# A change to a kernel

A Trainium2 kernel in Tile for eight cores. Each change is traced through the code before it is run; then its result is given, and at the end why.

## The inputs

From the reference program:

~~~python
kernel_name = 'mk_flamingo_gated_d1_seqx_r4_1e1a6c'
~~~

The reference program's inputs, by name, type and shape, before any split over the cores:

~~~text
x: bfloat16 [8, 256, 512]
ctx_2048: bfloat16 [8, 256, 512]
g_xattn: bfloat16 [1]
g_ffn: bfloat16 [1]
L0_xattn_theta_w: bfloat16 [128, 256]
L0_xattn_theta_b: bfloat16 [128]
L0_xattn_phi_w: bfloat16 [128, 256]
L0_xattn_phi_b: bfloat16 [128]
L0_xattn_g_w: bfloat16 [128, 256]
L0_xattn_g_b: bfloat16 [128]
L0_xattn_ln_gamma: bfloat16 [128, 512]
L0_xattn_ln_beta: bfloat16 [128, 512]
L0_xattn_out_w: bfloat16 [256, 128]
L0_xattn_out_b: bfloat16 [256]
L0_ffn_w1: bfloat16 [2048, 512]
L0_ffn_w2: bfloat16 [2048, 512]
L0_ffn_w3: bfloat16 [512, 2048]
~~~

## The kernel

This version passes the check below.

~~~python
from concourse import mybir
from concourse import bass
from concourse.kernels.custom_comms.operand import get_peer_info
from concourse.libnrt import ArmIdentity
from concourse.masks import make_identity
A = mybir.AluOpType
F = mybir.ActivationFunctionType
X = mybir.AxisListType.X
XY = mybir.AxisListType.XY
ET = mybir.EngineType
bf = mybir.dt.bfloat16
f32 = mybir.dt.float32
f16 = mybir.dt.float16
u16 = mybir.dt.uint16
MAGIC = 1536.0
WMAGIC = 192.0
ARMS = 512
PA = {(arm.node_id_4, arm.logical): arm.pa for arm in (ArmIdentity(k, n=ARMS) for k in range(ARMS))}
CORES = ("core_a", "core_b", "hbm")
FLOOR_X = 1e-5 * (1e-5 * 1e-6) ** 0.5
FLOOR_H = 1e-5 * 1e-6**0.5
def input_shard_spec():
    return {
        "x": (CORES, None, None),
        "ctx_2048": (CORES, None, None),
        "L0_ffn_w1": (CORES, None),
        "L0_ffn_w2": (CORES, None),
        "L0_ffn_w3": (None, CORES),
    }
def kernel(tc, ins, outs):
    nc = tc.nc
    G = [list(range(8))]
    ins = {k: v[tuple(slice(None) for _ in v.shape)] for k, v in ins.items()}
    with (
        tc.sbuf_pool(name="sb", bufs=1) as sb,
        tc.psum_pool(name="ps", bufs=8) as ps,
        tc.manual_schedule(engines={ET.PE, ET.DVE, ET.Activation, ET.Pool, ET.SP}),
    ):
        bf_tile = lambda shape, name: sb.tile(shape, bf, name=name)
        wall = sb.tile([128, 8, 6], f32, name="wall")
        WR = [bf_tile([128, 8, 512], f"WR{i}") for i in range(4)] + [bf_tile([128, 8, 2, 512], "WR4")]
        Y = bf_tile([128, 2, 8, 512], "Y")
        loads = load(nc, ins, sb)
        with tc.collective(replica_groups=G, shared_outs=[wall[:], *(w[:] for w in WR), Y[:]], sems=12) as cc:
            body(tc, nc, cc, ins, outs[0][:, :, :], sb, ps, wall, WR, Y, loads)
def load(nc, ins, sb):
    V, S, P, T, D = nc.vector, nc.scalar, nc.gpsimd, nc.tensor, nc.sync
    x = ins["x"][0]
    ctx = ins["ctx_2048"][0]
    def st(shape, dt, name):
        return sb.tile(shape, dt, name=name)
    w1n = st([128, 2, 512], bf, "w1n")
    w2n = [st([128, 512], bf, f"w2n{i}") for i in range(2)]
    w3n = st([128, 4, 256], bf, "w3n")
    xt = st([128, 2, 512], bf, "xt")
    ct = st([128, 2, 512], bf, "ct")
    wth = st([128, 256], bf, "wth")
    wph = st([128, 256], bf, "wph")
    wg = st([128, 256], bf, "wg")
    wo = st([128, 2, 128], bf, "wo")
    gam = st([128, 512], bf, "gam")
    bet = st([128, 512], bf, "bet")
    thb = st([128, 1], bf, "thb")
    phb = st([128, 1], bf, "phb")
    gb = st([1, 128], bf, "gb")
    ob = st([128, 2], bf, "ob")
    gts = st([128, 2], bf, "gts")
    xv = x.rearrange("(a p) t -> p a t", p=128)
    idb = st([128, 128], bf, "idb")
    D.dma_start(out=xt[:, 0], in_=xv[:, 0])
    S.dma_start(out=xt[:, 1], in_=xv[:, 1])
    D.dma_start(out=wph[:], in_=ins["L0_xattn_phi_w"])
    S.dma_start(out=wth[:], in_=ins["L0_xattn_theta_w"])
    D.dma_start(out=wg[:], in_=ins["L0_xattn_g_w"])
    D.dma_start(out=ct[:], in_=ctx.rearrange("(a p) t -> p a t", p=128))
    make_identity(nc, idb[:])
    P.dma_start(out=gb[:], in_=ins["L0_xattn_g_b"].unsqueeze(0))
    P.dma_start(out=thb[:], in_=ins["L0_xattn_theta_b"].unsqueeze(1))
    P.dma_start(out=phb[:], in_=ins["L0_xattn_phi_b"].unsqueeze(1))
    D.dma_start(out=w1n[:], in_=ins["L0_ffn_w1"].rearrange("(a p) t -> p a t", p=128))
    D.dma_start(out=w3n[:], in_=ins["L0_ffn_w3"].rearrange("(a p) t -> p a t", p=128))
    for i in range(2):
        D.dma_start(out=w2n[i][:], in_=ins["L0_ffn_w2"][i * 128 : (i + 1) * 128])
    D.dma_start(out=wo[:], in_=ins["L0_xattn_out_w"].rearrange("(a p) t -> p a t", p=128))
    D.dma_start(out=bet[:], in_=ins["L0_xattn_ln_beta"])
    D.dma_start(out=gam[:], in_=ins["L0_xattn_ln_gamma"])
    with nc.allow_non_contiguous_dma(reason="two bias columns"):
        D.dma_start(out=ob[:], in_=ins["L0_xattn_out_b"].rearrange("(a p) -> p a", p=128), allow_slow_non_contiguous=True)
    return w1n, w2n, w3n, xt, ct, wth, wph, wg, wo, gam, bet, thb, phb, gb, ob, gts, idb
def body(tc, nc, cc, ins, out, sb, ps, wall, WR, Y, loads):
    V, S, P, T, D = nc.vector, nc.scalar, nc.gpsimd, nc.tensor, nc.sync
    w1n, w2n, w3n, xt, ct, wth, wph, wg, wo, gam, bet, thb, phb, gb, ob, gts, idb = loads
    def st(shape, dt, name):
        return sb.tile(shape, dt, name=name)
    def bank(shape=(128, 512), dt=f32, name="bank"):
        return ps.tile(list(shape), dt, name=name, tag="bank")
    P.dma_start(out=gts[:, 0:1], in_=ins["g_xattn"].partition_broadcast(128))
    P.dma_start(out=gts[:, 1:2], in_=ins["g_ffn"].partition_broadcast(128))
    idh = st([128, 128], f16, "idh")
    onesb = st([128, 128], bf, "onesb")
    onesf = st([128, 128], f32, "onesf")
    onesm = st([128, 128], f32, "onesm")
    zb = st([128, 512], bf, "zb")
    mhalf = st([128, 4], f32, "mhalf")
    magic = st([128, 2], f32, "magic")
    epsv = st([128, 2], f32, "epsv")
    wabs = st([128, 6], f32, "wabs")
    gx = st([128, 4, 132], f16, "gx")
    V.memset(zb[:], 0.0)
    V.memset(onesb[:], 1.0)
    V.memset(onesf[:], 1.0)
    V.memset(onesm[:], 1.0 / (128 * 512))
    V.memset(mhalf[:], -0.5)
    V.memset(magic[:, 0:1], -MAGIC)
    V.memset(magic[:, 1:2], -WMAGIC)
    V.memset(wabs[:], 0.0)
    V.memset(gx[:, :, 128:132], 1.0)
    V.memset(epsv[:, 0:1], 0.0)
    V.memset(epsv[:, 1:2], 1e-5)
    V.tensor_copy(idh[:], idb[:])
    tg = st([128, 2], f32, "tg")
    dums = st([128, 1], f32, "dums")
    S.activation(dums[:], epsv[:, 0:1], F.Sqrt)
    def warm(p_, n):
        for _ in range(n):
            T.matmul(p_, lhsT=zb[:, 0:128], rhs=zb[:], start=True, stop=True)
    wTp = st([128, 2, 128], f16, "wTp")
    wTg = st([128, 2, 128], f16, "wTg")
    wTt = st([128, 2, 128], bf, "wTt")
    woT = st([128, 2, 128], f16, "woT")
    pth = bank(name="pth")
    warm(pth[:], 6)
    pTp = bank((128, 2, 128), bf, "pTp")
    for a in range(2):
        T.transpose(pTp[:, a, :], wph[:, a * 128 : (a + 1) * 128], idb[:])
    pT1 = bank((128, 2, 128), bf, "pT1")
    for a in range(2):
        T.transpose(pT1[:, a, :], wth[:, a * 128 : (a + 1) * 128], idb[:])
    warm(pth[:], 1)
    pTg = bank((128, 2, 128), bf, "pTg")
    for a in range(2):
        T.transpose(pTg[:, a, :], wg[:, a * 128 : (a + 1) * 128], idb[:])
    bs = st([128, 2, 6], f32, "bs")
    mv = st([128, 2, 2], f32, "mv")
    mu = st([128, 2], bf, "mu")
    nmu = st([128, 2], f32, "nmu")
    sd = st([128, 2], f32, "sd")
    rs = st([128, 2], f32, "rs")
    xc = st([128, 2, 512], f16, "xc")
    bph = st([128, 1], f32, "bph")
    aw = st([128, 3, 1024], bf, "aw")
    junk2 = st([128, 1024], bf, "junk2")
    csum = st([128, 2], f32, "csum")
    V.bn_stats(bs[:, 0, :], xt[:, 0, :])
    V.bn_stats(bs[:, 1, :], xt[:, 1, :])
    V.bn_aggr(mv[:, 0, :], bs[:, 0, :])
    V.bn_aggr(mv[:, 1, :], bs[:, 1, :])
    S.activation(sd[:], mv[:, :, 1], F.Sqrt, bias=epsv[:, 1:2])
    S.activation(dums[:], magic[:, 0:1], F.Exp)
    V.tensor_scalar(nmu[:], mv[:, :, 0], -1.0, None, op0=A.mult)
    for a in range(2):
        P.tensor_scalar(xc[:, a, :], xt[:, a, :], nmu[:, a : a + 1], 1.0, op0=A.add, op1=A.mult)
    V.tensor_copy(wTt[:], pT1[:])
    V.tensor_copy(mu[:], nmu[:])
    V.reciprocal(rs[:], sd[:])
    for a in range(2):
        V.tensor_scalar(wTp[:, a], pTp[:, a], rs[:, a : a + 1], None, op0=A.mult)
    for a in range(2):
        T.matmul(pth[:], lhsT=wTt[:, a, :], rhs=ct[:, a, :], start=a == 0, stop=a == 1)
    phi = [st([128, 256], f16, f"phi{i}") for i in range(2)]
    the = [st([128, 256], f16, f"the{i}") for i in range(2)]
    pmu = bank((128, 1), f32, "pmu")
    for a in range(2):
        T.matmul(pmu[:], lhsT=wTp[:, a], rhs=mu[:, a : a + 1], start=a == 0, stop=a == 1)
    pph = [bank((128, 256), f32, "pph") for _ in range(2)]
    for i in range(2):
        for a in range(2):
            T.matmul(pph[i][:], lhsT=wTp[:, a], rhs=xt[:, a, i * 256 : (i + 1) * 256], start=a == 0, stop=a == 1)
    for a in range(2):
        V.tensor_scalar(wTg[:, a], pTg[:, a], rs[:, a : a + 1], None, op0=A.mult)
    V.tensor_tensor(bph[:], phb[:], pmu[:], op=A.add)
    S.activation(the[0][:], pth[:, 0:256], F.Identity, bias=thb[:])
    pgx = bank((128, 4, 128), f32, "pgx")
    T.matmul(pgx[:], lhsT=onesb[0:1, :], rhs=gb[:].unsqueeze(1).to_broadcast([1, 4, 128]), start=True, stop=False, skip_group_check=True)
    def gmm(ss):
        for s in ss:
            for a in range(2):
                T.matmul(pgx[:, s, :], lhsT=xc[:, a, s * 128 : (s + 1) * 128], rhs=wTg[:, a],
                         start=False, stop=a == 1, skip_group_check=True)
    gmm((0, 1))
    pws = bank((128, 3), f32, "pws")
    wflat = {i: w[:].rearrange("p a t -> p (a t)") for i, w in ((0, w1n), (2, w3n))}
    def wabs1(i):
        V.tensor_scalar(aw[:, i, :].bitcast(u16), wflat[i].bitcast(u16), 0x7FFF, None, op0=A.bitwise_and)
    def wabs2(i):
        for c in range(8):
            T.matmul(pws[:, i : i + 1], lhsT=aw[:, i, c * 128 : (c + 1) * 128], rhs=onesb[:, 0:1],
                     start=i == 0 and c == 0, stop=c == 7, skip_group_check=True)
    V.tensor_scalar(phi[0][:], pph[0][:], bph[:], None, op0=A.add)
    S.activation(phi[1][:], pph[1][:], F.Identity, bias=bph[:])
    S.activation(the[1][:], pth[:, 256:512], F.Identity, bias=thb[:])
    wabs1(0)
    wabs1(2)
    nmx = st([128, 4], f32, "nmx")
    dg = st([128, 4, 128], bf, "dg")
    E = st([128, 4, 4, 128], f16, "E")
    rden = st([128, 4], f32, "rden")
    txT = st([128, 4, 128], f16, "txT")
    sqs = [st([128, 128], f16, f"sq{b}") for b in range(4)]
    Ssum = st([128, 5, 2], f32, "Ssum")
    V.memset(Ssum[:, 4, 0:1], 0.0)
    V.memset(Ssum[:, 4, 1:2], 512 * 1e-5)
    psc, pst, ptt = {}, {}, {}
    def scores(b):
        psc[b] = bank(name="psc")
        for i in range(2):
            T.matmul(psc[b][:, i * 256 : (i + 1) * 256], lhsT=the[b // 2][:, b % 2 * 128 : b % 2 * 128 + 128], rhs=phi[i][:],
                     start=i == 0, stop=True, skip_group_check=True)
    def scoresT(b):
        pst[b] = bank((128, 4, 128), f32, "pst")
        for s in range(4):
            T.matmul(pst[b][:, s, :], lhsT=phi[s // 2][:, s % 2 * 128 : s % 2 * 128 + 128],
                     rhs=the[b // 2][:, b % 2 * 128 : b % 2 * 128 + 128],
                     start=s == 0, stop=False, skip_group_check=True)
    def rowmax(b):
        V.tensor_reduce(nmx[:, b : b + 1], psc[b][:], axis=X, op=A.max, negate=True)
    def diag(b, E_=P):
        E_.tensor_scalar(dg[:, b, :], idb[:], nmx[:, b : b + 1], 1.0, op0=A.mult, op1=A.mult)
    def expo(b):
        T.matmul(pst[b][:], lhsT=onesb[:], rhs=dg[:, b, :].unsqueeze(1).to_broadcast([128, 4, 128]),
                 start=False, stop=True, skip_group_check=True)
        S.activation(E[:, b, :, :], pst[b][:], F.Exp)
    def values(b):
        ptt[b] = bank((128, 129), f32, "ptt")
        for s in range(4):
            T.matmul(ptt[b][:], lhsT=E[:, b, s, :], rhs=gx[:, s, 0:129], start=s == 0, stop=s == 3)
    def norm(b):
        S.activation(txT[:, b, :], ptt[b][:, 0:128], F.Copy, scale=rden[:, b : b + 1], accum_out=Ssum[:, b, 0:1])
    def vnorm(b):
        V.tensor_scalar(txT[:, b, :], ptt[b][:, 0:128], rden[:, b : b + 1], None, op0=A.mult, op1=A.add, accum_out=Ssum[:, b, 0:1])
    def flip(b):
        T.matmul(ptx[:, b * 128 : (b + 1) * 128], lhsT=txT[:, b, :], rhs=idh[:], start=True, stop=True, skip_group_check=True)
    def sstats(b):
        S.activation(sqs[b][:], txT[:, b, :], F.Square, accum_out=Ssum[:, b, 1:2])
    def stats(b):
        V.scalar_tensor_tensor(sqs[b][:], txT[:, b, :], 1.0, txT[:, b, :], op0=A.mult, op1=A.mult, accum_out=Ssum[:, b, 1:2])
    wsc = st([128, 3], f32, "wsc")
    wmean = st([128, 3], f32, "wmean")
    wq = [st([128, 2, 512], bf, f"wq{i}") for i in range(3)]
    wt3 = st([128, 2, 512], bf, "wt3")
    wt = [[st([128, 512], bf, f"wt{i}{j}")[:] for j in range(2)] for i in range(2)] + [[wt3[:, 0], wt3[:, 1]]]
    pwq = {}
    wsrc = [[(w1n[:, i], 0), (w2n[i][:], 1)] for i in range(2)]
    w3v = w3n[:].rearrange("p a t -> p (a t)").rearrange("p (h f) -> p h f", h=2)
    wsrc.append([(w3v[:, 0], 2), (w3v[:, 1], 2)])
    def ternary(E_, i, js=(0, 1)):
        for j in js:
            w, c = wsrc[i][j]
            E_.tensor_scalar(wq[i][:, j], w, wsc[:, c : c + 1], WMAGIC, op0=A.mult, op1=A.add)
    def wflip(i, js=(0, 1)):
        for j in js:
            pwq[i, j] = bank((128, 512), bf, "pwq")
            for k in range(4):
                if i < 2:
                    w = wq[i][:, j, k * 128 : (k + 1) * 128]
                else:
                    w = wq[i][:].rearrange("p h f -> p (h f)")[:, k * 256 + j * 128 : k * 256 + j * 128 + 128]
                T.transpose(pwq[i, j][:, k * 128 : (k + 1) * 128], w, idb[:])
    def wevac(i, j):
        S.activation(wt[i][j], pwq[i, j][:], F.Sign, bias=magic[:, 1:2])
    def send(out, in_, k, acquire):
        inc = cc.remote_dma_broadcast_einops(out, in_, remote_sem=cc.sems[k], repeat="R p f -> S p R f")
        cc.wait_inc(cc.sems[k], inc, acquire=[acquire])
    def wsend(i):
        if i < 4:
            send(WR[i][:], wt[i // 2][i % 2], 1 + i, WR[i][:])
        else:
            send(WR[4][:].rearrange("p r a t -> p r (a t)"), wt3[:].rearrange("p a t -> p (a t)"), 5, WR[4][:])
    nbet = st([128, 512], bf, "nbet")
    nbs = st([128, 1], f16, "nbs")
    tgI = st([128, 128], f16, "tgI")
    cm = st([128, 2], f32, "cm")
    scores(0)
    rowmax(0)
    scores(1)
    rowmax(1)
    scoresT(0)
    for i in range(2):
        S.activation(junk2[:, 0:512], w2n[i][:], F.Abs, accum_out=wabs[:, 2 + i : 3 + i])
    wabs2(0)
    wabs2(2)
    S.activation(wabs[:, 0:5:4], pws[:, 0:3:2], F.Copy)
    diag(0)
    send(wall[:], wabs[:], 0, wall[:])
    diag(1)
    scores(2)
    rowmax(2)
    scores(3)
    rowmax(3)
    diag(2)
    diag(3, V)
    gmm((2, 3))
    S.activation(gx[:, :, 0:128], pgx[:], F.Copy)
    scoresT(1)
    expo(0)
    bank(name="spare")
    scoresT(2)
    expo(1)
    scoresT(3)
    expo(2)
    expo(3)
    S.activation(tg[:], gts[:], F.Tanh)
    for a in range(2):
        V.tensor_scalar(junk2[:, 512:1024], ct[:, a, :], 1.0, None, op0=A.mult, op1=A.add, accum_out=csum[:, a : a + 1])
    pwm = bank((128, 48), f32, "pwm")
    T.matmul(pwm[:], lhsT=onesf[:], rhs=wall[:].rearrange("p r f -> p (r f)"), start=True, stop=True)
    for b in range(4):
        values(b)
    V.tensor_reduce(wmean[:], pwm[:].rearrange("p (r f h) -> p f r h", f=3, h=2), axis=XY, op=A.add)
    V.tensor_scalar(wmean[:], wmean[:], 1.0 / (2048 * 512), 1e-5, op0=A.mult, op1=A.max)
    V.reciprocal(rden[:, 0:1], ptt[0][:, 128:129])
    V.reciprocal(wsc[:], wmean[:])
    V.reciprocal(rden[:, 1:2], ptt[1][:, 128:129])
    ternary(V, 0, (0,))
    ternary(P, 0, (1,))
    ternary(P, 1, (0,))
    vnorm(0)
    V.reciprocal(rden[:, 2:3], ptt[2][:, 128:129])
    norm(1)
    sstats(1)
    vnorm(2)
    V.reciprocal(rden[:, 3:4], ptt[3][:, 128:129])
    sstats(0)
    wflip(0, (0,))
    wevac(0, 0)
    wsend(0)
    vnorm(3)
    stats(2)
    stats(3)
    pwo = bank((128, 2, 128), bf, "pwo")
    for a in range(2):
        T.transpose(pwo[:, a, :], wo[:, a, :], idb[:])
    wflip(0, (1,))
    S.activation(woT[:], pwo[:], F.Copy, scale=tg[:, 0:1])
    with nc.allow_low_precision(reason="a row sum that only enters a mean"):
        S.activation(nbet[:], bet[:], F.Copy, scale=-1.0, accum_out=nbs[:])
    wevac(0, 1)
    V.tensor_scalar(tgI[:], idb[:], tg[:, 0:1], None, op0=A.mult)
    S.activation(dums[:], magic[:, 0:1], F.Silu)
    ptx = bank(name="ptx")
    for b in range(4):
        flip(b)
    pw = [(bank((128, 256), f32, "pw0a"), 0, 0, 256), (bank((128, 256), f32, "pw0b"), 0, 256, 512), (bank(name="pw1"), 1, 0, 512)]
    for p_, a, i, j in pw[:2]:
        T.matmul(p_[:], lhsT=idb[:], rhs=xt[:, a, i:j], start=True, stop=False)
    pln = bank((128, 10), f32, "pln")
    T.matmul(pln[:], lhsT=onesm[:], rhs=Ssum[:].rearrange("p b f -> p (b f)"), start=True, stop=True)
    pc = bank((128, 2), f32, "pc")
    for a in range(2):
        T.matmul(pc[:, a : a + 1], lhsT=woT[:, a, :], rhs=nbs[:], start=True, stop=True, skip_group_check=True)
    T.matmul(pw[2][0][:], lhsT=idb[:], rhs=xt[:, 1, :], start=True, stop=False)
    tob = st([128, 2], f32, "tob")
    tgn = st([128, 1], f32, "tgn")
    V.tensor_scalar(tgn[:], tg[:, 0:1], 1.0 / 512, None, op0=A.mult)
    ln = st([128, 4], f32, "ln")
    z = st([128, 512], f32, "z")
    h1 = st([128, 512], f16, "h1")
    hs = st([128, 1], f16, "hs")
    pcs = st([128, 2], f32, "pcs")
    V.tensor_reduce(ln[:, 0:2], pln[:].rearrange("p (b f) -> p f b", f=2), axis=X, op=A.add)
    V.scalar_tensor_tensor(ln[:, 2:3], ln[:, 0:1], ln[:, 0:1], ln[:, 1:2], op0=A.mult, op1=A.subtract, reverse1=True)
    P.tensor_tensor(ln[:, 3:4], ln[:, 2:3], mhalf[:, 0:1], op=A.pow)
    wsend(1)
    ternary(P, 1, (1,))
    ternary(P, 2)
    V.scalar_tensor_tensor(z[:], ptx[:], ln[:, 0:1], gam[:], op0=A.subtract, op1=A.mult)
    V.scalar_tensor_tensor(pcs[:], pc[:], 1.0 / 512, mv[:, :, 0], op0=A.mult, op1=A.subtract)
    for p_, a, i, j in pw:
        T.matmul(p_[:], lhsT=woT[:, a, :], rhs=bet[:, i:j], start=False, stop=False)
    for p_, a, i, j in pw:
        T.matmul(p_[:], lhsT=tgI[:], rhs=ct[:, a, i:j], start=False, stop=False)
    pc2 = bank((128, 2), f32, "pc2")
    with nc.allow_low_precision(reason="a row sum that only enters a mean"):
        V.scalar_tensor_tensor(h1[:], z[:], ln[:, 3:4], nbet[:], op0=A.mult, op1=A.max, accum_out=hs[:])
    V.scalar_tensor_tensor(cm[:], csum[:], tgn[:], pcs[:], op0=A.mult, op1=A.subtract, reverse1=True)
    for a in range(2):
        T.matmul(pc2[:, a : a + 1], lhsT=woT[:, a, :], rhs=hs[:], start=True, stop=True, skip_group_check=True)
    for p_, a, i, j in pw:
        T.matmul(p_[:], lhsT=woT[:, a, :], rhs=h1[:, i:j], start=False, stop=True)
    wflip(1)
    wflip(2)
    nm = st([128, 2], f32, "nm")
    x1 = st([128, 2, 512], f32, "x1")
    xs = st([128, 2, 4], f32, "xs")
    xm = [st([128, 260], f32, "xm0a"), st([128, 256], f32, "xm0b"), st([128, 512], f32, "xm1")]
    P.memset(xm[0][:, 256:260], FLOOR_X)
    q1 = st([128, 2, 512], f16, "q1")
    q1T = st([128, 2, 4, 128], bf, "q1T")
    dq = st([128, 2, 4], f32, "dq")
    sab = st([128, 2, 2], f32, "sab")
    V.scalar_tensor_tensor(nm[:], pc2[:], -1.0 / 512, cm[:], op0=A.mult, op1=A.add)
    S.activation(xm[0][:, 0:256], pw[0][0][:], F.Identity, bias=nm[:, 0:1])
    S.activation(xm[1][:], pw[1][0][:], F.Identity, bias=nm[:, 0:1])
    S.activation(xm[2][:], pw[2][0][:], F.Identity, bias=nm[:, 1:2])
    for i in range(2):
        S.activation(junk2[:, 0:256], xm[i][:, 0:256], F.Square, accum_out=xs[:, 0, i : i + 1])
    for i in range(2):
        wevac(1, i)
    S.activation(junk2[:, 0:512], xm[2][:], F.Square, accum_out=xs[:, 1, 0:1])
    def xquant1(a):
        if a:
            V.tensor_reduce(xs[:, 1, 2:3], xm[2][:], axis=X, op=A.max, apply_absolute_value=True)
            V.tensor_scalar(dq[:, 1, 0:1], xs[:, 1, 2:3], FLOOR_X, 1.0 / 127, op0=A.max, op1=A.mult)
        else:
            V.tensor_reduce(xs[:, 0, 2:3], xm[0][:, 0:257], axis=X, op=A.max, apply_absolute_value=True)
            V.tensor_reduce(xs[:, 0, 3:4], xm[1][:], axis=X, op=A.max, apply_absolute_value=True)
            V.tensor_scalar(dq[:, 0, 0:1], xs[:, 0, 2:3], xs[:, 0, 3:4], 1.0 / 127, op0=A.max, op1=A.mult)
    def xquant2(a, n):
        V.reciprocal(dq[:, a, 1:2], dq[:, a, 0:1])
        for c in range(0, 512, n):
            x_, i = (xm[2], c) if a else (xm[c // 256], c % 256)
            V.tensor_scalar(q1[:, a, c : c + n], x_[:, i : i + n], dq[:, a, 1:2], MAGIC, op0=A.mult, op1=A.add)
    KV = (1.0 + 1e-6) / 512
    def xscale1(a):
        if a:
            V.tensor_scalar(dq[:, 1, 2:3], xs[:, 1, 0:1], 1e-11 / KV, None, op0=A.add)
        else:
            V.tensor_scalar(dq[:, 0, 2:3], xs[:, 0, 0:1], xs[:, 0, 1:2], 1e-11 / KV, op0=A.add, op1=A.add)
        P.tensor_tensor(dq[:, a, 2:3], dq[:, a, 2:3], mhalf[:, 0:1], op=A.pow)
    def xscale2(a):
        V.tensor_scalar(dq[:, a, 3:4], dq[:, a, 2:3], dq[:, a, 0:1], KV**-0.5, op0=A.mult, op1=A.mult)
    def xscale3(a):
        V.tensor_scalar(sab[:, a, :], wmean[:, 0:2], dq[:, a, 3:4], None, op0=A.mult)
    def xflip(a, n):
        for i in range(0, 4, n):
            pq = bank((128, n, 128), f16, "pq")
            for k in range(n):
                T.transpose(pq[:, k, :], q1[:, a, (i + k) * 128 : (i + k + 1) * 128], idh[:])
            V.tensor_scalar_add(q1T[:, a, i : i + n, :], pq[:], -MAGIC)
    xquant1(0)
    xquant2(0, 128)
    xflip(0, 1)
    xscale1(0)
    xquant1(1)
    xscale2(0)
    xquant2(1, 256)
    xscale3(0)
    xscale1(1)
    for i in range(2):
        wsend(2 + i)
    for i in range(2):
        wevac(2, i)
    wsend(4)
    V.tensor_copy(tob[:], ob[:])
    V.scalar_tensor_tensor(tob[:], tob[:], tg[:, 0:1], nm[:], op0=A.mult, op1=A.subtract)
    for x_, (_, a, i, j) in zip(xm, pw):
        P.tensor_scalar(x1[:, a, i:j], x_[:, 0 : j - i], tob[:, a : a + 1], 1.0, op0=A.add, op1=A.mult)
    h = st([128, 2, 2048], bf, "h")
    sl = st([128, 4, 512], f32, "sl")
    hst = st([128, 2, 8], f32, "hst")
    hsc = st([128, 2, 8], f32, "hsc")
    hq = st([128, 2, 2048], f16, "hq")
    hT = st([128, 2, 16, 128], bf, "hT")
    pab, ph, slj = {}, {}, {}
    def upmm(a, j, i):
        pab[a, j, i] = bank(name="pab")
        rr = slice(4 * (j % 2), 4 * (j % 2) + 4)
        for k in range(4):
            T.matmul(pab[a, j, i][:].rearrange("p (r f) -> p r f", r=4), lhsT=q1T[:, a, k, :],
                     rhs=WR[2 * (j // 2) + i][:, rr, k * 128 : (k + 1) * 128], start=k == 0, stop=k == 3)
    def silu(a, j):
        slj[a, j] = sl[:, len(slj) % 4, :]
        S.activation(slj[a, j], pab[a, j, 0][:], F.Silu, scale=sab[:, a, 0:1])
    def gate(a, j):
        hj = h[:, a, j * 512 : (j + 1) * 512]
        V.scalar_tensor_tensor(hj, pab[a, j, 1][:], sab[:, a, 1:2], slj[a, j], op0=A.mult, op1=A.mult)
        V.tensor_reduce(hst[:, a, 4 + j : 5 + j], hj, axis=X, op=A.max, apply_absolute_value=True)
    def square(a, j):
        S.activation(junk2[:, 0:512], h[:, a, j * 512 : (j + 1) * 512], F.Square, accum_out=hst[:, a, j : j + 1])
    def up2(a, js):
        for i in range(2):
            for j in js:
                upmm(a, j, i)
                if i == 0:
                    silu(a, j)
                else:
                    gate(a, j)
                    square(a, j)
    def hscale(a):
        V.tensor_reduce(hsc[:, a, 1:2], hst[:, a, 4:8], axis=X, op=A.max)
        V.tensor_scalar(hsc[:, a, 3:4], hsc[:, a, 1:2], FLOOR_H, 1.0 / 127, op0=A.max, op1=A.mult)
        V.reciprocal(hsc[:, a, 4:5], hsc[:, a, 3:4])
    def hquant(a, j, E_=V):
        js = slice(j * 512, (j + 1) * 512)
        E_.tensor_scalar(hq[:, a, js], h[:, a, js], hsc[:, a, 4:5], MAGIC, op0=A.mult, op1=A.add)
    def hflip(a, g):
        ph[g] = bank((128, 4, 128), f16, "ph")
        for i in range(4):
            c = g * 4 + i
            T.transpose(ph[g][:, i, :], hq[:, a, c * 128 : (c + 1) * 128], idh[:])
    def hevac(a, g, E_):
        if E_ is S:
            S.activation(hT[:, a, 4 * g : 4 * g + 4, :], ph[g][:], F.Identity, bias=magic[:, 0:1])
        else:
            V.tensor_scalar_add(hT[:, a, 4 * g : 4 * g + 4, :], ph[g][:], -MAGIC)
    def oscale1(a):
        V.tensor_reduce(hsc[:, a, 0:1], hst[:, a, 0:4], axis=X, op=A.add)
        V.tensor_scalar(hsc[:, a, 2:3], hsc[:, a, 0:1], 1.0 / 2048, 1e-6, op0=A.mult, op1=A.add)
        P.tensor_tensor(hsc[:, a, 2:3], hsc[:, a, 2:3], mhalf[:, 0:1], op=A.pow)
    def oscale2(a):
        V.tensor_scalar(hsc[:, a, 5:6], hsc[:, a, 2:3], hsc[:, a, 3:4], wmean[:, 2:3], op0=A.mult, op1=A.mult)
        V.tensor_scalar(hsc[:, a, 6:7], hsc[:, a, 5:6], tg[:, 1:2], None, op0=A.mult)
    def down(po, a, cs, cols=slice(0, 512)):
        for c in cs:
            j, r = c // 4, c % 4
            T.matmul(po[:], lhsT=hT[:, a, c, :], rhs=WR[4][:, 4 * (j % 2) + r, j // 2, cols], start=c == 0, stop=c == 15)
    for j in (0, 1):
        upmm(0, j, 0)
        silu(0, j)
    upmm(0, 0, 1)
    xflip(1, 2)
    xscale2(1)
    xscale3(1)
    gate(0, 0)
    upmm(0, 1, 1)
    gate(0, 1)
    square(0, 0)
    square(0, 1)
    up2(1, (0, 1))
    up2(0, (2, 3))
    hscale(0)
    hquant(0, 0)
    hquant(0, 1)
    hquant(0, 2)
    hquant(0, 3, P)
    oscale1(0)
    for j in (2, 3):
        upmm(1, j, 0)
        silu(1, j)
    upmm(1, 2, 1)
    hflip(0, 0)
    hflip(0, 1)
    hevac(0, 0, S)
    hevac(0, 1, S)
    gate(1, 2)
    upmm(1, 3, 1)
    hflip(0, 2)
    hflip(0, 3)
    hevac(0, 2, S)
    hevac(0, 3, V)
    gate(1, 3)
    oscale2(0)
    hscale(1)
    for j in range(4):
        hquant(1, j)
    square(1, 2)
    square(1, 3)
    ytmp = st([128, 256], f32, "ytmp")
    ov = out.rearrange("b (a p) t -> p a b t", p=128)
    halves = (slice(0, 256), slice(256, 512))
    pieces = [(a, cols) for a in range(2) for cols in halves]
    def gather(i):
        a, cols = pieces[i]
        ets = (ET.SP,) if i < 3 else (ET.SP, ET.Activation)
        for arm in tc.SwitchCoreId([ET.Pool, *ets], n=ARMS):
            rank = arm.logical % 8
            chip = [PA[arm.node_id_4, arm.logical - rank + r] for r in range(8)]
            if rank:
                to = get_peer_info(arm.pa, chip[0])
                k = 6 + i + (0 if i < 3 else (rank >= 4) + (rank == 7))
                cc.remote_dma(Y[:, a, rank, cols], Y[:, a, 0, cols], remote_sem=cc.sems[k], pid=to.peer_pid,
                              routing_id=to.peer_routing_id, dma_engine_mask=to.peer_dma_mask)
            else:
                if i == 3:
                    groups = ((1, 4, D), (4, 7, S), (7, 8, D))
                else:
                    groups = ((1, 8, D),)
                cc.wait_entry_barrier(synchronizes=[Y[:, a, 1:8, cols]])
                for k, (lo, hi, E_) in enumerate(groups):
                    inc = sum(get_peer_info(src, chip[0]).peer_dma_mask.bit_count() for src in chip[lo:hi])
                    cc.wait_inc(cc.sems[6 + i + k], inc, acquire=[Y[:, a, lo:hi, cols]])
                    rows = slice(lo if i >= 2 else 0, hi)
                    E_.dma_start(out=ov[:, a, rows, cols], in_=Y[:, a, rows, cols])
    pcols = [cols for _, cols in pieces[:3]] + [slice(256, 384), slice(384, 512)]
    po = [bank((128, cols.stop - cols.start), f32, "po") for cols in pcols]
    def yout(i):
        a, cols = i // 2 if i < 4 else 1, pcols[i]
        V.scalar_tensor_tensor(Y[:, a, 0, cols], po[i][:], hsc[:, a, 6:7], x1[:, a, cols], op0=A.mult, op1=A.add)
    down(po[0], 0, range(16), halves[0])
    S.activation(ytmp[:], po[0][:], F.Copy, scale=hsc[:, 0, 6:7])
    P.tensor_tensor(Y[:, 0, 0, halves[0]], ytmp[:], x1[:, 0, halves[0]], op=A.add)
    gather(0)
    down(po[1], 0, range(0, 12), halves[1])
    hflip(1, 0)
    hevac(1, 0, S)
    down(po[1], 0, range(12, 14), halves[1])
    hflip(1, 1)
    hevac(1, 1, V)
    down(po[1], 0, range(14, 16), halves[1])
    hflip(1, 2)
    hevac(1, 2, S)
    hflip(1, 3)
    yout(1)
    hevac(1, 3, V)
    oscale1(1)
    gather(1)
    oscale2(1)
    for i in (2, 3, 4):
        down(po[i], 1, range(16), pcols[i])
        yout(i)
        if i != 3:
            a, cols = pieces[min(i, 3)]
            S.dma_start(out=ov[:, a, 0:1, cols], in_=Y[:, a, 0:1, cols])
            gather(min(i, 3))
~~~

## The check

Each version is built for the chip and then run in the instruction-level simulator with its race detector on. The run must end, and the outputs must be finite and agree with the reference within bounds. A version can fail by a data race, a semaphore race, a deadlock, NaN or inf, wrong values, a read of memory that it has not written, or a refusal by the build. The simulator fills memory that was never written with NaN and refuses most reads of bytes that still belong to an earlier tile. Tile gives a tile its slot at its first write; tiles of one tag take their slots in the order in which the code first writes them, while other ready work may be reordered; a deadlock over slots is found when the kernel is built.

## Change 1, to the kernel above

~~~diff
--- before.py
+++ after.py
@@ -303,7 +303,6 @@
     S.activation(gx[:, :, 0:128], pgx[:], F.Copy)
     scoresT(1)
     expo(0)
-    bank(name="spare")
     scoresT(2)
     expo(1)
     scoresT(3)
@@ -323,29 +322,28 @@
     V.reciprocal(rden[:, 1:2], ptt[1][:, 128:129])
     ternary(V, 0, (0,))
     ternary(P, 0, (1,))
-    ternary(P, 1, (0,))
-    vnorm(0)
-    V.reciprocal(rden[:, 2:3], ptt[2][:, 128:129])
+    norm(0)
     norm(1)
+    for b in (2, 3):
+        V.reciprocal(rden[:, b : b + 1], ptt[b][:, 128:129])
+    for b in (2, 3):
+        vnorm(b)
+    sstats(0)
     sstats(1)
-    vnorm(2)
-    V.reciprocal(rden[:, 3:4], ptt[3][:, 128:129])
-    sstats(0)
     wflip(0, (0,))
     wevac(0, 0)
-    wsend(0)
-    vnorm(3)
     stats(2)
     stats(3)
     pwo = bank((128, 2, 128), bf, "pwo")
     for a in range(2):
         T.transpose(pwo[:, a, :], wo[:, a, :], idb[:])
     wflip(0, (1,))
-    S.activation(woT[:], pwo[:], F.Copy, scale=tg[:, 0:1])
+    P.tensor_scalar(tgI[:], idb[:], tg[:, 0:1], 1.0, op0=A.mult, op1=A.mult)
+    wsend(0)
     with nc.allow_low_precision(reason="a row sum that only enters a mean"):
         S.activation(nbet[:], bet[:], F.Copy, scale=-1.0, accum_out=nbs[:])
     wevac(0, 1)
-    V.tensor_scalar(tgI[:], idb[:], tg[:, 0:1], None, op0=A.mult)
+    V.tensor_scalar(woT[:], pwo[:], tg[:, 0:1], None, op0=A.mult)
     S.activation(dums[:], magic[:, 0:1], F.Silu)
     ptx = bank(name="ptx")
     for b in range(4):
@@ -371,8 +369,7 @@
     V.scalar_tensor_tensor(ln[:, 2:3], ln[:, 0:1], ln[:, 0:1], ln[:, 1:2], op0=A.mult, op1=A.subtract, reverse1=True)
     P.tensor_tensor(ln[:, 3:4], ln[:, 2:3], mhalf[:, 0:1], op=A.pow)
     wsend(1)
-    ternary(P, 1, (1,))
-    ternary(P, 2)
+    ternary(P, 1)
     V.scalar_tensor_tensor(z[:], ptx[:], ln[:, 0:1], gam[:], op0=A.subtract, op1=A.mult)
     V.scalar_tensor_tensor(pcs[:], pc[:], 1.0 / 512, mv[:, :, 0], op0=A.mult, op1=A.subtract)
     for p_, a, i, j in pw:
@@ -387,8 +384,6 @@
         T.matmul(pc2[:, a : a + 1], lhsT=woT[:, a, :], rhs=hs[:], start=True, stop=True, skip_group_check=True)
     for p_, a, i, j in pw:
         T.matmul(p_[:], lhsT=woT[:, a, :], rhs=h1[:, i:j], start=False, stop=True)
-    wflip(1)
-    wflip(2)
     nm = st([128, 2], f32, "nm")
     x1 = st([128, 2, 512], f32, "x1")
     xs = st([128, 2, 4], f32, "xs")
@@ -399,6 +394,9 @@
     dq = st([128, 2, 4], f32, "dq")
     sab = st([128, 2, 2], f32, "sab")
     V.scalar_tensor_tensor(nm[:], pc2[:], -1.0 / 512, cm[:], op0=A.mult, op1=A.add)
+    ternary(V, 2)
+    wflip(1)
+    wflip(2)
     S.activation(xm[0][:, 0:256], pw[0][0][:], F.Identity, bias=nm[:, 0:1])
     S.activation(xm[1][:], pw[1][0][:], F.Identity, bias=nm[:, 0:1])
     S.activation(xm[2][:], pw[2][0][:], F.Identity, bias=nm[:, 1:2])
~~~

### Trace

1. The diff, hunk by hunk.
- Hunk 1 removes `bank(name="spare")`, a PSUM tile of tag "bank".
- Hunk 2a: block 0 is normalised by `norm(0)` on ScalarE instead of `vnorm(0)`; `rden` columns 2 and 3 are both formed before `vnorm(2)` and `vnorm(3)`; `ternary(P, 1, (0,))` leaves; `sstats(0)` precedes `sstats(1)`. Buffers: `rden`, `txT`, `Ssum`, `sqs`, `ptt`.
- Hunk 2b: `tgI` is now written by Pool, `woT` by VectorE; `wsend(0)` moves after `wflip(0, (1,))`.
- Hunk 3: `ternary(P, 1)` covers both j; `ternary(P, 2)` leaves.
- Hunks 4 and 5: `wflip(1)`, `wflip(2)` move below the tiles and `nm`, with `ternary(V, 2)` before them.

2. Is `spare` a slot that mattered? Nothing writes or reads it, and a tile takes its slot at its first write. Even if the old sequence counted it, the new one must stand alone, so the first writes are counted from zero: pth 0, pTp 1, pT1 2, pTg 3, pmu 4, pph 5 and 6, pgx 7, psc0 8, psc1 9, pst0 10, pws 11 (the writes are in `wabs2(0)`), psc2 12, psc3 13, pst1 14, pst2 15, pst3 16, pwm 17, ptt0..3 18-21, pwq00 22, pwo 23, pwq01 24, ptx 25, pw0a 26, pw0b 27, pln 28, pc 29, pw1 30, pc2 31, pwq10 32, pwq11 33, pwq20 34, pwq21 35, four pq 36-39.

3. If the eight slots were taken in strict rotation, tile n would need tile n-8 released. First trips: psc0 (8) needs pth, last read by `S.activation(the[1][:], pth[:, 256:512]...)`, emitted earlier. pst1 (14) needs pph1, read by `phi[1]`. pst2 (15) needs pgx, read by `S.activation(gx[:, :, 0:128], pgx[:], F.Copy)` just before `scoresT(1)`, after `gmm((2, 3))` on the PE. pst3 (16) needs psc0, read by `rowmax(0)`. All readers are ahead of the request and depend on no later PE work.

4. Middle trips: ptt0 (18) needs pst0, read by the Exp of `expo(0)`. pwq00, pwo, pwq01 (22-24) need pst1, pst2, pst3, read by their Exps. ptx (25) needs pwm, read by the `wmean` reduce. pw0a (26) needs ptt0, now read by `norm(0)`; pw0b needs ptt1, `norm(1)`; pln and pc need ptt2 and ptt3, the two `vnorm`s. pw1 (30) needs pwq00, `wevac(0, 0)`; pc2 (31) needs pwo, now the VectorE `woT`.

5. Moved trips: pwq10 (32) needs pwq01, `wevac(0, 1)`; pwq11 needs ptx, read by `z`; pwq20 (34) needs pw0a, read by the `xm[0]` activation. That activation is emitted after `wflip(2)`. Is that a cycle? Its inputs are `nm` and the last `h1` matmul, both ahead of `wflip` on their engines; ScalarE's `wevac(1, i)` comes after all three `xm` activations, so ScalarE does not wait on pwq20 to reach them. pwq21 needs pw0b, likewise `xm[1]`. pq 36-39 need pln, pc, pw1, pc2, read by `ln`, `pcs`, `xm[2]`, `nm`. The `pab` tiles 40-43 need pwq10..21, read by `wevac(1, i)` and `wevac(2, i)`, emitted before the `upmm` calls. No slot cycle.

6. PE order in hunks 4 and 5: between the old and new places of `wflip(1)` there are tile declarations, a Pool memset and VectorE `nm`; no PE instruction. PE order is therefore unchanged. VectorE runs `nm`, then `ternary(V, 2)`, then `xquant1(0)`. `nm` needs pc2, whose matmuls precede. PE waits in `wflip(2)` for that ternary, which waits only on `wsc` and `w3n`. ScalarE waits in `wevac(1, ...)` for `wflip(1)`, which needs Pool's `ternary(P, 1)`. The wait graph is acyclic here.

7. Is anything of `wq` missed? Before: j=0 and j=1 of index 1 by two Pool calls, index 2 by Pool. Now `ternary(P, 1)` has default js (0, 1), and `ternary(V, 2)` writes both halves of `wq[2]`, 2x512 columns. `wflip(2)` reads columns k*256 + j*128 up to 1023 at most, all written. Values: w*scale + 192 rounded to bf16, whose spacing is 1 between 128 and 256, the form of `ternary(V, 0, (0,))`. Complete.

8. `norm(0)` on ScalarE: Copy with `scale=rden[:, 0:1]`, accumulating into `Ssum[:, 0, 0:1]`. `rden[:, 0:1]` is written by VectorE before, and Tile supplies the semaphore. `Ssum` columns: blocks 0 and 1 column 0 by ScalarE `norm`, column 1 by `sstats(0)`, `sstats(1)`; blocks 2 and 3 by `vnorm` and `stats`; block 4 by memsets. All ten are written before `pln`. `sstats(0)` reads a `txT` block written two ScalarE instructions earlier. The Trainium skill warns that same-engine read-after-write needs a semaphore; Tile adds it for these tracked tiles, as it does for VectorE `rden` feeding `vnorm`.

9. Operand legality: `P.tensor_scalar(tgI[:], idb[:], tg[:, 0:1], 1.0, ...)` touches SBUF only, so the rule that GpSimd cannot access PSUM is respected. `tg` comes from the Tanh, emitted before. fp16 output from Pool already occurs in `xc`. `V.tensor_scalar(woT[:], pwo[:], ...)` has one PSUM input, bf16, which VectorE may read; shapes are [128, 2, 128] on both sides. `ternary(V, 2)` has SBUF operands only.

10. PSUM bank conflicts: `woT` reads the bank of pwo while the PE goes on to `wflip(0, (1,))` in a different live tile, hence another bank. pc2 reuses pwo's slot at the earliest after that read.

11. Pool order is now ternary(0,1), `tgI`, the send of `wt[0][0]`, the pow into `ln[:, 3:4]`, send 1, `ternary(P, 1)`. The send needs `wevac(0, 0)`, which needs `wflip(0, (0,))` and VectorE's ternary. The pow needs `Ssum`, all from ScalarE and VectorE. None depends on a later Pool instruction. How `cc.wait_inc` places its wait is not printed; sends keep the order k = 0, 1, 2 with separate `cc.sems[k]`, and every core runs the same order, sending before its wait.

12. ScalarE order: norm 0, norm 1, sstats 0, sstats 1, `wevac(0, 0)`, nbet, `wevac(0, 1)`, Silu. `woT` on VectorE follows `stats(3)` and waits on the `pwo` transposes and on `tg`, whose Tanh is emitted before; PE reaches those transposes after `wflip(0, (0,))`, which waits on an earlier VectorE ternary. `pc` needs `woT` and `nbs`, both ahead.

13. Weighing: no value changes beyond engine rounding, no buffer loses its writer, and slots stay acyclic even under strict rotation. The riskiest access, if the slots went in strict rotation, is pwq20 taking pw0a's bank, closed by the `xm[0]` activation depending only on `nm` and earlier matmuls. The forecast is a pass.

Verdict before the run: it passes the check (chance of passing: 90 in 100).

### Result

The version passed the check.

## Why change 1 passed

A near version produced NaN or inf:

~~~text
concourse.bass_interp.WorkerFailure: Worker process crashed during simulation: 1 (exit code 1), 2 (exit code 1), 3 (exit code 1), 4 (exit code 1), 5 (exit code 1), 6 (exit code 1), 7 (exit code 1), 8 (exit code 1)
Worker 1 raised bass_rust.NonfiniteError: pwq_476 has 65536 nan elements, 100%
(The other workers' errors are in this exception's `raised`, and on stderr.)
~~~

From that version to this one:

~~~diff
--- before.py
+++ after.py
@@ -304,5 +304,4 @@
     scoresT(1)
     expo(0)
-    bank(name="spare")
     scoresT(2)
     expo(1)
@@ -386,6 +385,4 @@
     for p_, a, i, j in pw:
         T.matmul(p_[:], lhsT=woT[:, a, :], rhs=h1[:, i:j], start=False, stop=True)
-    wflip(1)
-    wflip(2)
     nm = st([128, 2], f32, "nm")
     x1 = st([128, 2, 512], f32, "x1")
@@ -399,4 +396,6 @@
     V.scalar_tensor_tensor(nm[:], pc2[:], -1.0 / 512, cm[:], op0=A.mult, op1=A.add)
     ternary(V, 2)
+    wflip(1)
+    wflip(2)
     S.activation(xm[0][:, 0:256], pw[0][0][:], F.Identity, bias=nm[:, 0:1])
     S.activation(xm[1][:], pw[1][0][:], F.Identity, bias=nm[:, 0:1])
~~~

The riskiest place is the transposes of `wq[2]`. In the near version `wflip(1)` and `wflip(2)` stood before `nm`, while `ternary(V, 2)`, the only writer of `wq[2]`, came after it. The PE transposes therefore read `wq[2]` before any instruction had written it. The simulator fills unwritten memory with NaN, and its message fits: "pwq_476 has 65536 nan elements, 100%", where 65536 is 128 x 512, one whole `pwq` tile. The message does not say which `pwq` it is; a tile of `wflip(2)` is likely.

The rule comes from the code and the message: dependencies follow the order in which instructions are written, so a read placed ahead of its writer gets no wait for it. Here `ternary(P, 1)` and `ternary(V, 2)` both precede the two flips, so each transpose reads finished data.

In the starting kernel `ternary(P, 2)` stood above the flips and protected the same lines. The near version also still held `bank(name="spare")`. That tile is never written, so by the rule of first write it takes no slot; its removal alone is not run. The moved flips also close no slot cycle: even in strict rotation the third and fourth `pwq` would wait for the readers of `pw0a` and `pw0b`, `xm[0]` and `xm[1]`, which do not depend on these flips.

On a chip. No chip run of this version is shown, and a pass in the simulator leaves that open.

The trace in hindsight. Step 7 decided it: it lists the writers of `wq[1]` and `wq[2]`, finds both halves of each covered, and names `wflip(2)` as the reader. Step 6 has the order, "PE waits in `wflip(2)` for that ternary", which holds only because the ternary now stands above the flip; the trace does not say that this is what the move secures. It named the slot of `pw0a` as the riskiest access instead.

The first-write count recounts correctly: pc2 is 31, the last `pwq` 35, the four pq 36-39. Step 5 errs in one detail: only 40-42 are `pab` tiles, and 43 is the first pq of `xflip(1, 2)`, which is written before `upmm(0, 1, 1)`. Even in strict rotation its slot would wait only for the reader of pwq21, `wevac(2, 1)`, which is emitted earlier, so the conclusion of no slot cycle stands.

Step 11 left `cc.wait_inc` open: by default it only declares a coming count and holds no engine, so moving `wsend(0)` on Pool's queue adds no hold there. The pass settles the slot doubts, since a deadlock over slots is found when the kernel is built.

To carry over. When a producer is moved to another engine or place and its consumer moves too, check in written order that every write that a read needs stands above that read; Tile gives the read no wait for a write that is written later.
